# A change to a kernel

A Trainium2 kernel in raw Bass. Each change is traced through the code before it is run; then its result is given, and at the end why.

## The inputs

From the reference program:

~~~python
kernel_name = 'mk_early_fusion_d1_tok_img1024_r4_02913f'
~~~

The reference program's inputs, by name, type and shape:

~~~text
x: float32 [8, 256, 256, 3]
txt: float32 [8, 128, 256]
L0_tok_ccm: float32 [3, 3]
L0_tok_ccm_bias: float32 [3]
L0_tok_shifts: float32 [3, 16]
L0_tok_slopes: float32 [3, 16]
L0_tok_conv_w: float32 [3, 1]
L0_tok_conv_b: float32 [1]
L0_attn_W_DKV: float32 [256, 64]
L0_attn_W_UK: float32 [64, 256]
L0_attn_W_UV: float32 [64, 256]
L0_attn_W_UQ: float32 [256, 256]
L0_attn_W_O: float32 [256, 256]
L0_ffn_router_w: float32 [256, 8]
L0_ffn_w1: float32 [8, 256, 1024]
L0_ffn_w2: float32 [8, 1024, 256]
L0_ffn_bias: float32 [1, 1, 256]
~~~

## The kernel

This version passes the check below. Parts that the changes do not touch are left out, as marked.

~~~python
from contextlib import ExitStack
import numpy as np
import concourse.bass as bass
from concourse import mybir
F32 = mybir.dt.float32
F32R = mybir.dt.float32r
BF16 = mybir.dt.bfloat16
I32 = mybir.dt.int32
U32 = mybir.dt.uint32
ALU = mybir.AluOpType
ACT = mybir.ActivationFunctionType
AX_X = mybir.AxisListType.X
P = 128
B = 8
NT = 3
T = NT * P
DIM = 256
KC = DIM // P
LAT = 64
HEADS = 16
HD = DIM // HEADS
HALF = HEADS // 2
CH = 3
PTS = 16
E = 8
TOPK = 2
FFN = 1024
FC = FFN // P
TILES = B * NT
CAP = TILES * P // E
CT = CAP // P
SLOTS = TOPK * E * CAP
EPS = 1e-5
SCALE = 1.0 / np.sqrt(HD)
MASKED = -1.0e30
Q_PARTS = (0, 0, 0, 1, 1, 2)
K_PARTS = (0, 1, 2, 0, 1, 0)
MROW = len(Q_PARTS) * HD
MPARTS = 2
SROWS = MROW + MPARTS
GH = 4
BANK_TILES = ((0, 2), (1,))
NW = KC * FFN
TOKENS = B * T
OUT_ROWS = TOKENS + P
ROW = DIM + 4
ROUTER_STEPS = 29
RANK_STEP = 14
FAR = float(1 << 20)
NPRM = 9 + 3 + 48 + 48 + 3 + 1 + DIM
MAT_UK = KC * P + KC * DIM
MAT_WO = MAT_UK + 2 * DIM
NMAT = MAT_WO + KC * DIM + KC * E
def rows_to_all(ap, n):
    return bass.AP(tensor=ap.tensor, offset=ap.offset, ap=[[0, P], [1, n]])
def build(nc, x, txt, params, mats, w1, w2, out):
    slot_rows = nc.dram_tensor("slot_rows", [SLOTS, ROW], F32, kind="Internal").ap()
    with ExitStack() as ctx:
        def sb(name, shape, dt=F32, where=None):
            return (where or ctx).enter_context(nc.sbuf_tensor(name, shape, dt))
        banks = [ctx.enter_context(nc.psum_tensor(f"bank{i}", [P, 512], F32)) for i in range(2)]
        s_bank = ctx.enter_context(nc.psum_tensor("s_bank", [P, 3, 512], F32))
        t_bank = ctx.enter_context(nc.psum_tensor("t_bank", [P, 3, 512], F32))
        ident = sb("ident", [P, P])
        wr = [sb(f"wr{i}", [P, NW]) for i in range(2)]
        w_in = [ctx.enter_context(nc.semaphore(f"w_in{i}")) for i in range(2)]
        sent = [ctx.enter_context(nc.semaphore(f"sent{q}")) for q in range(2)]
        sent_last = ctx.enter_context(nc.semaphore("sent_last"))
        res_out = ctx.enter_context(nc.semaphore("res_out"))
        common = (ident, banks, s_bank, t_bank, sb)
        routed = (sent, sent_last, res_out)
        front(nc, common, wr, w_in, routed, x, txt, params, mats, w1, w2, slot_rows, out)
        experts(nc, common, wr, w_in, routed, w1, w2, slot_rows, out)
def front(nc, common, wr, w_in, routed, x, txt, params, mats, w1, w2, slot_rows, out):
    ident, banks, s_bank, t_bank, sb = common
    sent, sent_last, res_out = routed
    IT = NT - 1
    W = DIM
    KE = TOPK * E
    NG = 2
    FIRST, LAST = -1, 2 * B + 4
    def live(b):
        return 0 <= b < B
    def turn_live(n):
        return 0 <= n < 2 * B
    def late(b):
        return 2 <= b < B
    with ExitStack() as own:
        def buf(name, shape, dt=F32):
            return sb(name, shape, dt, own)
        def sem(name):
            return own.enter_context(nc.semaphore(name))
        hid = buf("hid", [P, B, NT, DIM])
# ... lines 94 to 100 left out
        flag_i = buf("flag_i", [1, 1], I32)
        prm = buf("prm", [P, NPRM])
        bias = prm[:, NPRM - DIM:NPRM]
        ccm_t = prm[:, 0:9]
        cbias = prm[:, 9:12]
        shift_t = prm[:, 12:60]
        slope_t = prm[:, 60:108]
        conv_t = prm[:, 108:111]
        convb_t = prm[:, 111:112]
        curve_w = buf("curve_w", [P, CH * PTS])
        minus_s = buf("minus_s", [P, CH])
        warm = buf("warm", [P, NT])
        less = buf("less", [P, MPARTS * HALF * T // P], BF16)
        mat = buf("mat", [P, NMAT])
        dkv = mat[:, 0:KC * P].rearrange("p (c n) -> p c n", c=KC)
        uq = mat[:, KC * P:KC * P + KC * DIM].rearrange("p (c n) -> p c n", c=KC)
        uk = mat[:, MAT_UK:MAT_UK + DIM]
        uv = mat[:, MAT_UK + DIM:MAT_WO]
        wo = mat[:, MAT_WO:MAT_WO + KC * DIM].rearrange("p (c n) -> p c n", c=KC)
        rw = mat[:, MAT_WO + KC * DIM:NMAT].rearrange("p (c e) -> p c e", c=KC)
        xin = [wr[q][:, 0:CH * IT * W].rearrange("p (c j w) -> p c j w", j=IT, c=CH) for q in range(2)]
        acc = wr[0][:, IT * W * CH:NW].rearrange("p (j w) -> p j w", j=IT)
        g = buf("g", [P, CH, IT, W])
        r = buf("r", [P, CH, IT, W])
        stats = buf("stats", [P, NT, 6])
        mv = buf("mv", [P, NT, 2])
        ve = buf("ve", [P, NT])
        rstd = buf("rstd", [P, NT])
        xn = buf("xn", [P, NT, DIM])
        xnT = buf("xnT", [P, KC, T])
        ckvT = buf("ckvT", [P, T])
        part = [[buf(f"part{k}{i}", [P, T], BF16) for i in range(3)] for k in range(4)]
        qs = [[buf(f"qs{q}{h}", [SROWS, HALF, T], BF16) for h in range(2)] for q in range(2)]
        ks = [[buf(f"ks{q}{h}", [SROWS, HALF, T], BF16) for h in range(2)] for q in range(2)]
        vb = [buf(f"vb{q}", [P, NT, HEADS, 32]) for q in range(2)]
        mx = buf("mx", [P, NG, NT, GH])
        ms = buf("ms", [P, NG, NT, MPARTS, GH], BF16)
        mT = buf("mT", [MPARTS * GH, NG, T], BF16)
        pt = buf("pt", [P, 4, 2, 2 * T])
        cx = buf("cx", [P, NG, T])
        rs = buf("rs", [P, NG, NT, GH])
        cxn = [buf(f"cxn{q}", [P, NT, P]) for q in range(2)]
        cn = buf("cn", [P, KC, T])
        tri = buf("tri", [P, P], BF16)
        ones = buf("ones", [P, P], BF16)
        iota_i = buf("iota_i", [P, TOPK, E], I32)
        base_i = buf("base_i", [P, TOPK, E], I32)
        iota_e = buf("iota_e", [P, TOPK, E])
        base = buf("base", [P, TOPK, E])
        token = buf("token", [P, TILES + 1], I32)
        empty = buf("empty", [P, 1, ROW])
        stats2 = buf("stats2", [P, NT, 6])
        mv2 = buf("mv2", [P, NT, 2])
        ve2 = buf("ve2", [P, NT])
        rstd2 = buf("rstd2", [P, NT])
        row = [buf(f"row{q}", [P, NT, ROW]) for q in range(2)]
        rowT = buf("rowT", [P, KC, T])
        logits = buf("logits", [P, NT, E])
        top = buf("top", [P, NT, 8])
        top_i = buf("top_i", [P, NT, 8], U32)
        top_f = buf("top_f", [P, NT, TOPK])
        shifted = buf("shifted", [P, NT, E])
        expd = buf("expd", [P, NT, E])
        ssum = buf("ssum", [P, NT])
        rsum = buf("rsum", [P, NT])
        etop = buf("etop", [P, NT, TOPK])
        oh = buf("oh", [P, NT, TOPK, E])
        ohb = buf("ohb", [P, NT, KE], BF16)
        seen = buf("seen", [P, NT + 1, KE], BF16)
        pick = buf("pick", [P, NT, TOPK, E])
        ranked = buf("ranked", [P, NT, TOPK, E])
        rank = buf("rank", [P, NT, TOPK])
        first = buf("first", [P, NT, TOPK])
        full = buf("full", [P, NT, TOPK])
        slot_f = buf("slot_f", [P, NT, TOPK])
        slot_i = [buf(f"slot_i{q}", [P, NT, TOPK], I32) for q in range(2)]
        consts = sem("consts")
        masks = sem("masks")
        ones_made = sem("ones_made")
        minus_made = sem("minus_made")
        minus_in = sem("minus_in")
        curve_made = sem("curve_made")
        warm_made = sem("warm_made")
        stack_soft = sem("stack_soft")
        routes_ready = sem("routes_ready")
        prm_in = sem("prm_in")
        mats_in = sem("mats_in")
        rest_in = sem("rest_in")
        text_in = [sem(f"text_in{i}") for i in range(2)]
        x_in = [sem(f"x_in{q}") for q in range(2)]
        empty_made = sem("empty_made")
        zeroed = sem("zeroed")
        prepared = sem("prepared")
        shifts_made = sem("shifts_made")
        g_base = sem("g_base")
        g_step = sem("g_step")
        relu_done = sem("relu_done")
        acc_step = sem("acc_step")
        more_step = sem("more_step")
# ... lines 200 to 255 left out
        PIECES = 4
        def logit_bank(b):
            return C[:, T:T + NT * E] if b < B - 2 else s_bank[:, 0, 0:NT * E]
        def rank_bank(b):
            return C[:, T:T + NT * KE] if b < B - 2 else s_bank[:, 1, 0:NT * KE]
        def project_bank(b, k):
            return s_bank[:, 2, :] if b == B - 1 and k else M[0]
        def rows_bank(b, c):
            return M[1] if b == B - 1 and c else M[0]
        EARLY = 2
        EARLY_ORDER = (((0, 0), (1, 0), (2, 0), (0, 1), (1, 1), (3, 0), (0, 2), (1, 2), (2, 1), (3, 1), (2, 2), (3, 2)),
                       tuple((k, i) for half in ((0, 1), (2, 3)) for i in range(3) for k in half))
        EARLY_BANKS = (("s0", "s1", "s2", "t0"), (1, "C", 1, "C"))
        def bank_of(key):
            if key == "C":
                return C
            return M[key] if key in (0, 1) else (s_bank if key[0] == "s" else t_bank)[:, int(key[1]), :]
        def qk_step(b, k, stage):
            return 12 * b + (EARLY_ORDER[b].index((k, stage)) if b < EARLY else 3 * k + stage) + 1
        def part_made(b, k, stage):
            if b == 0:
                mine = [(kk, i) for kk, i in EARLY_ORDER[0] if kk % 2 == k % 2]
                return (part_dve if k % 2 else part_sb), mine.index((k, stage)) + 1
            return part_sb, qk_step(b, k, stage) - 6
        def part_key(b, k):
            return EARLY_BANKS[b][k] if b < EARLY else 1
        def stack_count(b, half):
            return 16 * (NL * (b + 1) - (len(K_PARTS) if half == 0 else 0))
        def stack(queue, b, k, stage, landed=None):
            half, s = k // 2, k % 2
            dst = (ks if s else qs)[b % 2][half]
            queue.wait_ge(*part_made(b, k, stage))
            if b >= 2 and stage == 0:
                queue.wait_ge(t_ready, 12 * (2 * (b - 2) + half + 1))
            for at, piece in enumerate(K_PARTS if s else Q_PARTS):
                if piece == stage:
                    queue.dma_start(dst[at:MROW:len(Q_PARTS)], part[k][stage][:, :]).then_inc(landed or stack_in[half], 16)
        block = own.enter_context(nc.Block())
        @block.sync
        def _(sp):
            def load_x(b):
                if b >= 2:
                    sp.wait_ge(g_step, 6 * (b - 2) + 6)
                sp.dma_start(xin[b % 2].rearrange("p c j w -> p (c j w)"), x[b]).then_inc(x_in[b % 2], 16)
            def empty_rows(i):
                if i == 0:
                    sp.wait_ge(empty_made, 3)
                    sp.dma_start(out[TOKENS:OUT_ROWS, :], empty[:, 0, 0:DIM]).then_inc(zeroed, 16)
                share = SLOTS // P // PIECES
                flat = slot_rows.rearrange("(a p) d -> p a d", p=P)
                sp.dma_start(flat[:, i * share:(i + 1) * share, :],
                             empty[:, :, :].to_broadcast([P, share, ROW])).then_inc(zeroed, 16)
            def store(b):
                if b < B - 1:
                    sp.wait_ge(res_done, b + 1)
                else:
                    sp.wait_ge(res_last, 1)
                sp.dma_start(out[b * T:(b + 1) * T, :].rearrange("(t p) d -> p t d", p=P),
                             hid[:, b, :, :]).then_inc(res_out, 16)
            load_x(0)
            sp.wait_ge(x_in[0], 16)
            sp.dma_start(mat[:, 0:MAT_WO], mats[:, 0:MAT_WO]).then_inc(mats_in, 16)
            load_x(1)
            sp.dma_start(mat[:, MAT_WO:NMAT], mats[:, MAT_WO:NMAT]).then_inc(rest_in, 16)
            sp.dma_start(hid[:, 1:B, NT - 1, :], txt[1:B].rearrange("b p d -> p b d")).then_inc(text_in[1], 16)
            load_x(2)
            for i in range(3):
                stack(sp, 0, 0, i)
            for i in range(3):
                for k in (2, 3):
                    stack(sp, 0, k, i)
            for n in range(FIRST, LAST):
                b = n // 2
                if n % 2 == 0:
                    if b + 1 == 1:
                        for i in range(3):
                            for k in (2, 3):
                                stack(sp, 1, k, i)
                    elif live(b + 1):
                        for i in range(3):
                            stack(sp, b + 1, 3, i)
                    if live(b + 2) and live(b + 4):
                        load_x(b + 4)
                    if live(b - 2):
                        store(b - 2)
                    if b + 2 == B:
                        sp.wait_ge(tok_done, B)
                        for i, w in enumerate(weight_layouts(w1, w2, 0)):
                            sp.dma_start(wr[i][:, :].rearrange("p (c f) -> p c f", f=w.shape[2]),
                                         w).then_inc(w_in[i], 16)
                else:
                    if b + 2 == 1:
                        for i in range(3):
                            for k in (0, 1):
                                stack(sp, 1, k, i)
                        load_x(3)
                    elif live(b + 2):
                        for k in range(3):
                            for i in range(3):
                                stack(sp, b + 2, k, i)
                if 0 <= n < PIECES:
                    empty_rows(n)
            for i in range(2):
                sp.wait_ge(w_in[i], 16)
            sp.wait_ge(zeroed, 16 * (PIECES + 1))
        @block.gpsimd
        def _(pool):
            pool.memset(ident[:, :], 0.0).then_inc(consts, 1)
            pool.memset(eps_t[:, :], EPS).then_inc(consts, 1)
            pool.memset(neg_half[:, :], -0.5).then_inc(consts, 1)
            pool.wait_ge(consts, 3)
            pool.affine_select(out=ident[:, :], in_=ident[:, :], compare_op=ALU.not_equal, fill=1.0, base=0,
                               pattern=[[-1, P]], channel_multiplier=1).then_inc(consts, 1)
            pool.wait_ge(consts, 4)
            pool.tensor_copy(ident_b[:, :], ident[:, :]).then_inc(consts, 1)
            pool.memset(less[:, :], -1.0).then_inc(minus_made, 1)
            pool.memset(minus_b[:, :], 0.0).then_inc(masks, 1)
            pool.memset(mask_q[:, :], 0.0).then_inc(masks, 1)
            pool.memset(mask_k[:, :], 0.0).then_inc(masks, 1)
            pool.wait_ge(masks, 3)
            pool.affine_select(out=minus_b[:, :], in_=minus_b[:, :], compare_op=ALU.not_equal, fill=-1.0, base=0,
                               pattern=[[-1, P]], channel_multiplier=1).then_inc(masks, 1)
            pool.affine_select(out=mask_q[:, :], in_=mask_q[:, :], compare_op=ALU.is_ge, fill=MASKED, base=0,
                               pattern=[[-1, P]], channel_multiplier=1).then_inc(masks, 1)
            pool.affine_select(out=mask_k[:, :], in_=mask_k[:, :], compare_op=ALU.is_ge, fill=MASKED, base=0,
                               pattern=[[1, P]], channel_multiplier=-1).then_inc(masks, 1)
            pool.wait_ge(prm_in, 16)
            pool.tensor_scalar(minus_s[:, :], shift_t.rearrange("p (c n) -> p c n", c=CH)[:, :, 0], -1.0, None,
                               ALU.mult).then_inc(shifts_made, 1)
            for c in range(CH):
                pool.tensor_scalar(curve_w[:, c * PTS:(c + 1) * PTS], slope_t[:, c * PTS:(c + 1) * PTS],
                                   conv_t[:, c:c + 1], None, ALU.mult).then_inc(curve_made, 1)
            pool.memset(empty[:, :, :], 0.0).then_inc(empty_made, 1)
            pool.iota(token[:, :], pattern=[[P, TILES + 1]], base=0, channel_multiplier=1).then_inc(empty_made, 1)
            pool.wait_ge(empty_made, 2)
            pool.tensor_copy(empty[:, 0, DIM:DIM + 1].bitcast(I32), token[:, TILES:TILES + 1]).then_inc(empty_made, 1)
            pool.wait_ge(empty_made, 3)
            for q in range(2):
                pool.memset(vb[q][:, :, :, HD:2 * HD], 1.0).then_inc(ones_made, 1)
            pool.wait_ge(ones_made, 2)
            def rstds(b):
                pool.wait_ge(var_done, NT * b + NT)
                pool.tensor_tensor(ve[:, :], mv[:, :, 1], eps_t[:, :], ALU.add).then_inc(ve_done, 1)
                pool.wait_ge(ve_done, b + 1)
                pool.tensor_tensor(rstd[:, :], ve[:, :], neg_half[:, :], ALU.pow).then_inc(rstd_done, 1)
            def rstds2(b):
                pool.wait_ge(var2_done, NT * b + NT)
                pool.tensor_tensor(ve2[:, :], mv2[:, :, 1], eps_t[:, :], ALU.add).then_inc(ve2_done, 1)
                pool.wait_ge(ve2_done, b + 1)
                pool.tensor_tensor(rstd2[:, :], ve2[:, :], neg_half[:, :], ALU.pow).then_inc(rstd2_done, 1)
            def residual(b):
                pool.wait_ge(row_done, (NT + 1) * b + NT + 1)
                pool.tensor_tensor(hid[:, b, :, :], hid[:, b, :, :],
                                   bias.rearrange("p (o d) -> p o d", o=1).to_broadcast([P, NT, DIM]),
                                   ALU.add).then_inc(res_done, 1)
            def send(b, i):
                q, (k, t) = b % 2, divmod(i, NT)
                pool.indirect_dma_start(
                    out=slot_rows, out_offset=bass.IndirectOffsetOnAxis(ap=slot_i[q][:, t, k:k + 1], axis=0),
                    in_=row[q][:, t, :], in_offset=None, bounds_check=SLOTS - 1,
                    oob_is_err=False).then_inc(sent_last if b == B - 1 and k else sent[q], 16)
            def paced(n, p):
                if turn_live(n):
                    pool.wait_ge(exp_done, 3 * (4 * n + p) + 1)
            rstds(0)
            pool.memset(tri[:, :], 1.0).then_inc(routes_ready, 1)
            pool.memset(ones[:, :], 1.0).then_inc(routes_ready, 1)
            pool.memset(seen[:, :, :], 0.0).then_inc(routes_ready, 1)
            pool.iota(iota_i[:, :, :], pattern=[[0, TOPK], [1, E]], base=0,
                      channel_multiplier=0).then_inc(routes_ready, 1)
            pool.iota(base_i[:, :, :], pattern=[[E * CAP, TOPK], [CAP, E]], base=0,
                      channel_multiplier=0).then_inc(routes_ready, 1)
            for q in range(2):
                pool.memset(row[q][:, :, DIM + 1 + TOPK:ROW], 0.0).then_inc(routes_ready, 1)
            pool.wait_ge(routes_ready, 7)
            pool.affine_select(out=tri[:, :], in_=tri[:, :], compare_op=ALU.is_gt, fill=0.0, base=0,
                               pattern=[[1, P]], channel_multiplier=-1).then_inc(routes_ready, 1)
            pool.tensor_copy(iota_e[:, :, :], iota_i[:, :, :]).then_inc(routes_ready, 1)
            pool.tensor_copy(base[:, :, :], base_i[:, :, :]).then_inc(routes_ready, 1)
            for i in range(3):
                stack(pool, 0, 1, i, stack_soft)
            rstds(1)
            for n in range(FIRST, LAST):
                b = n // 2
# ... lines 440 to 450 left out
                else:
                    if live(b - 1):
                        rstds2(b - 1)
                    if b == 2:
                        pool.wait_ge(zeroed, 16 * (PIECES + 1))
# ... lines 456 to 471 left out
        def _(pe):
# ... lines 473 to 558 left out
            def project(b, k):
# ... lines 560 to 562 left out
                for at, t in enumerate((0, 1) if k == 0 else (2,)):
                    for c in range(KC):
                        mm = pe.matmul(dst[:, at * DIM:(at + 1) * DIM], cn[:, c, t * P:(t + 1) * P], wo[:, c, :],
# ... lines 566 to 598 left out
            def token_values(b, i, bank):
                take(bank, v_sb, 2 * b + i + 1)
                for at, t in enumerate((0, 1) if i == 0 else (2,)):
                    mm = pe.matmul(M[bank][:, at * DIM:(at + 1) * DIM], ckvT[:, t * P:(t + 1) * P], uv[:, :],
# ... lines 603 to 612 left out
            def router(b):
# ... lines 614 to 616 left out
                for t in range(NT):
                    for c in range(KC):
                        mm = pe.matmul(dst[:, t * E:(t + 1) * E], rowT[:, c, t * P:(t + 1) * P], rw[:, c, :],
# ... lines 620 to 751 left out
        def _(act):
# ... lines 753 to 821 left out
            def token_values(b, i, bank):
# ... lines 823 to 825 left out
                tiles = slice(0, 2) if i == 0 else slice(2, 3)
                src = M[bank][:, 0:(2 - i) * DIM].rearrange("p (t h d) -> p t h d", h=HEADS, d=HD)
                act.activation(vb[b % 2][:, tiles, :, 0:HD], src, ACT.Copy).then_inc(v_sb, 1)
# ... lines 829 to 930 left out
        def _(dve):
# ... lines 932 to 957 left out
            def normalise(n, grp):
# ... lines 959 to 963 left out
                by = rs[:, grp, :, :].rearrange("p j (h o) -> p j h o", o=1).to_broadcast([P, NT, GH, HD])
                dve.tensor_tensor(dst, src, by, ALU.mult).then_inc(cxn_done, 1)
            def residual(b, k):
                dve.wait_ge(wo_ps, 2 * b + k + 1)
                tiles = slice(0, 2) if k == 0 else slice(2, 3)
                src = project_bank(b, k)[:, 0:(2 - k) * DIM].rearrange("p (t d) -> p t d", d=DIM)
                dve.tensor_tensor(hid[:, b, tiles, :], hid[:, b, tiles, :], src, ALU.add).then_inc(hid_add, 1)
            def colours(b, i):
# ... lines 972 to 976 left out
                dve.scalar_tensor_tensor(out=g[:, d, :, :], in0=xin[b % 2][:, c, :, :],
                                         scalar=ccm_t[:, c * CH + d:c * CH + d + 1], in1=g[:, d, :, :],
                                         op0=ALU.mult, op1=ALU.add).then_inc(g_step, 1)
            def curve(b, channels=range(CH)):
                for c in channels:
                    dve.wait_ge(relu_done, CH * b + c + 1)
                    if c == 0:
                        dve.tensor_scalar(acc, r[:, 0, :, :], curve_w[:, 0:1], convb_t[:, 0:1],
                                          ALU.mult, ALU.add).then_inc(acc_step, 1)
                    else:
                        dve.wait_ge(acc_step, CH * b + c)
                        dve.scalar_tensor_tensor(out=acc, in0=r[:, c, :, :],
                                                 scalar=curve_w[:, c * PTS:c * PTS + 1], in1=acc,
                                                 op0=ALU.mult, op1=ALU.add).then_inc(acc_step, 1)
            def curve_rest(b):
                dve.wait_ge(acc_step, CH * b + CH)
                dve.sem_inc(passed, 1)
                with dve.If(more_points):
                    with dve.Fori(1, PTS) as i:
# ... lines 996 to 999 left out
                        for c in range(CH):
                            dve.wait_ge(more_step, done + CH + c)
                            dve.scalar_tensor_tensor(out=acc, in0=r[:, c, :, :],
                                                     scalar=curve_w[:, bass.ds(c * PTS + i, 1)], in1=acc,
                                                     op0=ALU.mult, op1=ALU.add).then_inc(more_step, 1)
# ... lines 1005 to 1037 left out
            def scaled2(b):
# ... lines 1039 to 1042 left out
                for t in range(NT):
                    dve.tensor_scalar(row[q][:, t, 0:DIM], hid[:, b, t, :], mv2[:, t, 0:1], rstd2[:, t:t + 1],
                                      ALU.subtract, ALU.mult).then_inc(row_done, 1)
                dve.tensor_copy(row[q][:, :, DIM:DIM + 1].bitcast(I32),
                                token[:, NT * b:NT * b + NT].rearrange("p (t o) -> p t o", o=1)).then_inc(row_done, 1)
            def choose(b):
# ... lines 1049 to 1053 left out
                dve.tensor_tensor(shifted[:, :, :], logits[:, :, :], top[:, :, 0:1].to_broadcast([P, NT, E]),
# ... lines 1055 to 1063 left out
            def mark(b):
                dve.wait_ge(step, steps[0])
                then(dve.tensor_copy(top_f[:, :, :], top_i[:, :, 0:TOPK]))
                for c in range(TOPK):
                    then(dve.tensor_tensor(oh[:, :, c, :], iota_e[:, 0:1, :].to_broadcast([P, NT, E]),
                                           top_f[:, :, c:c + 1].to_broadcast([P, NT, E]), ALU.is_equal), c == 1)
                then(dve.tensor_copy(ohb[:, :, :], oh[:, :, :, :].rearrange("p t k e -> p t (k e)")))
                for t in range(NT):
                    ins = dve.tensor_tensor(seen[:, t + 1, :], seen[:, t, :], ohb[:, t, :], ALU.add)
# ... lines 1073 to 1076 left out
            def weigh(b):
                q = b % 2
                dve.wait_ge(gate_exp, b + 1)
                then(dve.tensor_reduce(ssum[:, :], expd[:, :, :], AX_X, ALU.add), False)
# ... lines 1081 to 1083 left out
                then(dve.tensor_reduce(etop[:, :, :], pick[:, :, :, :], AX_X, ALU.add))
                then(dve.tensor_tensor(row[q][:, :, DIM + 1:DIM + 1 + TOPK], etop[:, :, :],
                                       rsum[:, :].rearrange("p (t o) -> p t o", o=1).to_broadcast([P, NT, TOPK]),
                                       ALU.mult), False)
                for t in range(NT):
                    then(dve.tensor_tensor(pick[:, t, :, :], base[:, :, :], oh[:, t, :, :], ALU.mult), t == NT - 1)
                then(dve.tensor_reduce(first[:, :, :], pick[:, :, :, :], AX_X, ALU.add), False)
                dve.wait_ge(rank_ps, b + 1)
                then(dve.tensor_copy(seen[:, 0, :], seen[:, NT, :]), False)
            def place(b):
                q = b % 2
                then(dve.tensor_reduce(rank[:, :, :], ranked[:, :, :, :], AX_X, ALU.add))
                then(dve.tensor_scalar(full[:, :, :], rank[:, :, :], float(CAP), FAR, ALU.is_ge, ALU.mult), False)
                then(dve.tensor_tensor(slot_f[:, :, :], rank[:, :, :], first[:, :, :], ALU.add))
                then(dve.tensor_tensor(slot_f[:, :, :], slot_f[:, :, :], full[:, :, :], ALU.add))
# ... lines 1099 to 1108 left out
            def last_residual(b):
                dve.wait_ge(row_done, (NT + 1) * b + NT + 1)
                dve.tensor_tensor(hid[:, b, :, :], hid[:, b, :, :],
                                  bias.rearrange("p (o d) -> p o d", o=1).to_broadcast([P, NT, DIM]),
                                  ALU.add).then_inc(res_last, 1)
# ... lines 1114 to 1208 left out
def s_region(bank, j, i):
    w = (j + 1) * P
    if j == 2:
        return bank[:, i, 0:w], w
    if j == 1:
        return bank[:, 2, i * w:(i + 1) * w], w
    return bank[:, i, T:T + P], w
def pair_region(bank, j):
    w = (j + 1) * P
    if j == 2:
        return bank[:, 0:2, 0:w]
    if j == 1:
        return bank[:, 2, :].rearrange("p (i c) -> p i c", i=2)
    return bank[:, 0:2, T:T + P]
def weight_layouts(w1, w2, e):
    return w1[e].rearrange("(c p) f -> p c f", p=P), w2[e].rearrange("(c p) d -> p c d", p=P)
def experts(nc, common, wr, w_in, routed, w1, w2, slot_rows, out):
    ident, banks, s_bank, t_bank, sb = common
    sent, sent_last, res_out = routed
    U = TOPK * E
    NX = 4
    with ExitStack() as own:
        def buf(name, shape, dt=F32):
            return sb(name, shape, dt, own)
        def sem(name):
            return own.enter_context(nc.semaphore(name))
        wh = [[buf(f"wh{i}{q}", [P, NW], F32R) for q in range(2)] for i in range(2)]
        wl = [[buf(f"wl{i}{q}", [P, NW], F32R) for q in range(2)] for i in range(2)]
        xr = [buf(f"xr{i}", [P, CT, ROW]) for i in range(NX)]
        xh = [buf(f"xh{k}", [P, KC, CAP], F32R) for k in range(TOPK)]
        xl = [buf(f"xl{k}", [P, KC, CAP], F32R) for k in range(TOPK)]
        h = [buf(f"h{i}", [P, CAP]) for i in range(2)]
        hh = buf("hh", [P, FC, CAP], F32R)
        hl = buf("hl", [P, FC, CAP], F32R)
        yo = [buf(f"yo{k}", [P, CT, DIM]) for k in range(TOPK)]
        w_split = [sem(f"w_split{i}") for i in range(2)]
        w_first = [sem(f"w_first{i}") for i in range(2)]
        x_in = [sem(f"e_x_in{i}") for i in range(NX)]
        x_ps = sem("x_ps")
        xh_done = sem("xh_done")
        xl_done = sem("xl_done")
        w_high = [sem(f"w_high{i}") for i in range(2)]
        h_ps = sem("h_ps")
        gelu_done = sem("gelu_done")
# ... lines 1253 to 1259 stand in the diff
        y_banks = [banks[0][:, 0:DIM], banks[1][:, 0:DIM], s_bank[:, KC, 0:DIM]]
        ROWS_AT = 4
        PIECE = 256
        PIECES = [slice(at, at + PIECE) for at in range(0, NW, PIECE)]
        def steps(u):
            return FC * u
        def last_in_bank(u, f):
            if f >= NH:
                return steps(u) + f - NH
            return steps(u - 1) + max(g for g in range(FC) if g % NH == f % NH)
        block = own.enter_context(nc.Block())
        def rows_of(dram, u):
            return dram.rearrange("(s t p) d -> s p t d", t=CT, p=P)[(u % TOPK) * E + u // TOPK]
        @block.sync
        def _(sp):
            def load_rows(u):
                sp.dma_start(xr[u % NX][:, :, :], rows_of(slot_rows, u)).then_inc(x_in[u % NX], 16)
            def load_weights(e, i):
                w = weight_layouts(w1, w2, e)[i]
                sp.wait_ge(w_split[i], 2 * e)
                sp.dma_start(wr[i][:, :].rearrange("p (c f) -> p c f", f=w.shape[2]), w).then_inc(w_in[i], 16)
            sp.wait_ge(sent[0], 16 * (B // 2) * NT * TOPK)
            sp.wait_ge(sent[1], 16 * ((B // 2) * NT * TOPK - NT))
            load_rows(0)
            sp.wait_ge(sent_last, 16 * NT)
            for u in range(1, NX):
                load_rows(u)
            for i in range(2):
                load_weights(1, i)
            for u in range(U):
                i, e = u % 2, u // 2 + 2
# ... lines 1291 to 1297 stand in the diff
            def split(e, i):
                q = e % 2
                pool.wait_ge(w_in[i], 16 * (e + 1))
                if e >= 2:
                    if i == 0:
                        pool.wait_ge(h_ps, steps(TOPK * (e - 1)))
                    else:
                        pool.wait_ge(y_ps, CT * TOPK * (e - 1))
                for cols in PIECES:
                    pool.tensor_copy(wh[i][q][:, cols], wr[i][:, cols]).then_inc(w_high[i], 1)
                pool.wait_ge(w_high[i], len(PIECES) * e)
                for cols in PIECES:
                    m = pool.tensor_tensor(wl[i][q][:, cols], wr[i][:, cols], wh[i][q][:, cols].bitcast(F32),
# ... lines 1311 to 1327 stand in the diff
            split(1, 0)
            split(1, 1)
            for u in range(U):
                if u:
                    add_rows(u - 1)
                e = (u + 3) // 2
# ... lines 1334 to 1340 stand in the diff
                act.wait_ge(x_ps, u + 1)
                if u >= 2:
                    act.wait_ge(h_ps, steps(u - 1))
                act.activation(xh[u % TOPK][:, :, :], x_banks, ACT.Copy).then_inc(xh_done, 1)
            def hidden(u, f):
                at = steps(u) + f
                act.wait_ge(h_ps, at + 1)
                act.activation(hh[:, f, :], h_banks[f % NH], ACT.Gelu_apprx_tanh)
                if at >= 2:
                    act.wait_ge(hl_done, at - 1)
                act.activation(h[f % 2][:, :], h_banks[f % NH], ACT.Gelu_apprx_tanh).then_inc(gelu_done, 1)
# ... lines 1352 to 1358 stand in the diff
                                   scale=xr[u % NX][:, t, DIM + 1 + k:DIM + 2 + k]).then_inc(y_sb, 1)
            def first_high(i):
                act.wait_ge(w_in[i], 16)
                for half in range(2):
                    cols = slice(half * NW // 2, (half + 1) * NW // 2)
                    act.activation(wh[i][0][:, cols], wr[i][:, cols], ACT.Copy).then_inc(w_first[i], 1)
            first_high(0)
            rows(0)
            first_high(1)
            rows(1)
            for f in range(FC):
                hidden(0, f)
            for u in range(U):
                for f in range(FC):
                    if u + 1 < U and f < FC - 1:
                        hidden(u + 1, f)
                    if u + 2 < U and f == ROWS_AT:
                        rows(u + 2)
                results(u)
                if u + 1 < U:
                    hidden(u + 1, FC - 1)
        @block.vector
        def _(dve):
            def rows(u):
                dve.wait_ge(xh_done, u + 1)
                dve.tensor_tensor(xl[u % TOPK][:, :, :], x_banks, xh[u % TOPK][:, :, :].bitcast(F32),
                                  ALU.subtract).then_inc(xl_done, 1)
            def hidden(u, f):
                at = steps(u) + f
                dve.wait_ge(gelu_done, at + 1)
                dve.tensor_tensor(hl[:, f, :], h[f % 2][:, :], hh[:, f, :].bitcast(F32),
                                  ALU.subtract).then_inc(hl_done, 1)
            for half in range(2):
                cols = slice(half * NW // 2, (half + 1) * NW // 2)
                dve.wait_ge(w_first[0], half + 1)
                dve.tensor_tensor(wl[0][0][:, cols], wr[0][:, cols], wh[0][0][:, cols].bitcast(F32),
                                  ALU.subtract).then_inc(w_split[0], 1)
            rows(0)
            rows(1)
            for f in range(FC):
                hidden(0, f)
            for u in range(U):
                for f in range(FC):
                    if u + 1 < U:
                        hidden(u + 1, f)
                    if u + 2 < U and f == ROWS_AT:
                        rows(u + 2)
        @block.tensor
        def _(pe):
            def transpose_rows(u):
                rows = xr[u % NX]
                pe.wait_ge(x_in[u % NX], 16 * (u // NX + 1))
                if u:
                    pe.wait_ge(xl_done, u)
                for t in range(CT):
                    for c in range(KC):
                        m = pe.transpose(s_bank[:, c, t * P:(t + 1) * P], rows[:, t, c * P:(c + 1) * P], ident[:, :])
                m.then_inc(x_ps, 1)
            def hidden(u, f):
                q, k = (u // TOPK) % 2, u % TOPK
                w1h, w1l = (w[0][q][:, :].rearrange("p (c f) -> p c f", c=KC) for w in (wh, wl))
                cols = slice(f * P, (f + 1) * P)
                if f == 0:
                    pe.wait_ge(xl_done, u + 1)
                    pe.wait_ge(w_split[0], 2 * (u // TOPK) + 2)
                if last_in_bank(u, f) >= 0:
                    pe.wait_ge(gelu_done, last_in_bank(u, f) + 1)
                parts = [(w, xx, c) for c in range(KC) for w, xx in ((w1h, xh[k]), (w1h, xl[k]), (w1l, xh[k]))]
                for i, (w, xx, c) in enumerate(parts):
# ... lines 1428 to 1440 stand in the diff
                    for i, (hx, w) in enumerate(((hh, w2h), (hh, w2l), (hl, w2h))):
                        m = pe.matmul(y_banks[t], hx[:, f, rows], w[:, f, :], start=(f == 0 and i == 0),
                                      stop=(f == FC - 1 and i == 2))
                    if f == FC - 1:
                        m.then_inc(y_ps, 1)
            transpose_rows(0)
# ... lines 1447 to 1459 stand in the diff
        a = np.asarray(a)
        rows = KC * P
        wide = np.zeros((rows, cols or a.shape[1]), a.dtype)
        wide[:a.shape[0], :a.shape[1]] = a
        return wide.reshape(KC, P, -1).transpose(1, 0, 2).reshape(P, -1)
    def of(name):
        return np.asarray(inputs[f"L0_{name}"])
    x = np.asarray(inputs["x"]).reshape(B, NT - 1, P, DIM, CH).transpose(0, 2, 4, 1, 3).reshape(B, P, -1)
    params = np.concatenate([of(f"tok_{n}").ravel() for n in _TOK] + [of("ffn_bias").ravel()])
    def by_depth(a):
        return a.reshape(-1, 2, HALF, HD).transpose(0, 1, 3, 2).reshape(-1, DIM)
    up = np.zeros((P, 2 * DIM), x.dtype)
    up[:LAT] = np.concatenate([by_depth(of("attn_W_UK")), of("attn_W_UV")], axis=1)
    mats = np.concatenate([by_rows(of("attn_W_DKV"), P), by_rows(by_depth(of("attn_W_UQ"))), up, by_rows(of("attn_W_O")),
                           by_rows(of("ffn_router_w"))], axis=1)
    return {"x": x, "txt": inputs["txt"], "params": params, "mats": mats, "w1": of("ffn_w1"), "w2": of("ffn_w2")}
def kernel(**inputs):
    import concourse.bacc as _bacc
    from concourse.bass_utils import run_bass_kernel_spmd as _run
    nc = _bacc.Bacc("TRN2", target_bir_lowering=False, num_devices=1)
    arrays, args = {}, []
    for name, data in laid_out(inputs).items():
        a = np.ascontiguousarray(data)
        arrays[f"in_{name}"] = a
        args.append(nc.dram_tensor(f"in_{name}", a.shape, mybir.dt.from_np(a.dtype), kind="ExternalInput").ap())
    out = nc.dram_tensor("out", (OUT_ROWS, DIM), F32, kind="ExternalOutput").ap()
    build(nc, *args, out)
    return _run(nc, [arrays], core_ids=[0]).results[0]["out"][:TOKENS].reshape(B, T, DIM)
~~~

## The check

Each version is built for the chip and then run in the instruction-level simulator with its race detector on. The run must end, and the outputs must be finite and agree with the reference within bounds. A version can fail by a data race, a semaphore race, a deadlock, NaN or inf, wrong values, a read of memory that it has not written, or a refusal by the build. The simulator fills memory that was never written with NaN and refuses most reads of bytes that still belong to an earlier tile.

## Change 1, to the kernel above

~~~diff
--- before.py
+++ after.py
@@ -1253,7 +1253,7 @@
         hl_done = sem("hl_done")
         y_ps = sem("y_ps")
         y_sb = sem("y_sb")
-        added = sem("added")
+        added = [sem(f"added{k}") for k in range(TOPK)]
         h_banks = [t_bank[:, 0, 0:CAP], t_bank[:, 1, 0:CAP], t_bank[:, 2, 0:CAP]]
         NH = len(h_banks)
         x_banks = s_bank[:, 0:KC, 0:CAP]
@@ -1291,7 +1291,7 @@
                 if e < E:
                     load_weights(e, i)
                 if u + NX < U:
-                    sp.wait_ge(added, 16 * CT * (u + 1))
+                    sp.wait_ge(added[u % TOPK], 16 * CT * (u // TOPK + 1))
                     load_rows(u + NX)
         @block.gpsimd
         def _(pool):
@@ -1311,17 +1311,17 @@
                                            ALU.subtract)
                 m.then_inc(w_split[i], 2)
             def add_rows(u):
-                pool.wait_ge(y_sb, CT * (u + 1))
-                if u:
-                    pool.wait_ge(added, 16 * CT * u)
-                else:
+                for k in range(TOPK if u >= TOPK else 0):
+                    pool.wait_ge(added[k], 16 * CT * (u // TOPK))
+                if u == 0:
                     pool.wait_ge(res_out, 16 * B)
                 for t in range(CT):
+                    pool.wait_ge(y_sb, CT * u + t + 1)
                     pool.indirect_dma_start(
                         out=out, out_offset=bass.IndirectOffsetOnAxis(
                             ap=xr[u % NX][:, t, DIM:DIM + 1].bitcast(I32), axis=0),
                         in_=yo[u % TOPK][:, t, :], in_offset=None, bounds_check=OUT_ROWS - 1,
-                        compute_op=ALU.add).then_inc(added, 16)
+                        compute_op=ALU.add).then_inc(added[u % TOPK], 16)
             pool.wait_ge(w_first[1], 2)
             pool.tensor_tensor(wl[1][0][:, :], wr[1][:, :], wh[1][0][:, :].bitcast(F32),
                                ALU.subtract).then_inc(w_split[1], 2)
@@ -1334,7 +1334,8 @@
                 if u and e < E:
                     split(e, 1 - u % 2)
             add_rows(U - 1)
-            pool.wait_ge(added, 16 * CT * U)
+            for k in range(TOPK):
+                pool.wait_ge(added[k], 16 * CT * E)
         @block.scalar
         def _(act):
             def rows(u):
@@ -1352,7 +1353,7 @@
             def results(u):
                 k = u % TOPK
                 if u >= TOPK:
-                    act.wait_ge(added, 16 * CT * (u - 1))
+                    act.wait_ge(added[k], 16 * CT * (u // TOPK))
                 for t in range(CT):
                     act.wait_ge(y_ps, CT * u + t + 1)
                     act.activation(yo[k][:, t, :], y_banks[t], ACT.Copy,
@@ -1428,13 +1429,13 @@
                     m = pe.matmul(h_banks[f % NH], w[:, c, cols], xx[:, c, :], start=(i == 0),
                                   stop=(i == len(parts) - 1))
                 m.then_inc(h_ps, 1)
-            def result(u, f):
+            def result(u, f, tiles=range(CT)):
                 q = (u // TOPK) % 2
                 w2h, w2l = (w[1][q][:, :].rearrange("p (c d) -> p c d", c=FC) for w in (wh, wl))
                 if f == 0:
                     pe.wait_ge(w_split[1], 2 * (u // TOPK) + 2)
                 pe.wait_ge(hl_done, steps(u) + f + 1)
-                for t in range(CT):
+                for t in tiles:
                     rows = slice(t * P, (t + 1) * P)
                     if f == 0 and u:
                         pe.wait_ge(y_sb, CT * (u - 1) + t + 1)
@@ -1447,13 +1448,15 @@
             transpose_rows(1)
             for f in range(FC):
                 hidden(0, f)
-            for u in range(U):
+            for u in range(U - 1):
                 for f in range(FC):
                     result(u, f)
-                    if u + 1 < U:
-                        hidden(u + 1, f)
+                    hidden(u + 1, f)
                     if u + 2 < U and f == ROWS_AT:
                         transpose_rows(u + 2)
+            for t in range(CT):
+                for f in range(FC):
+                    result(U - 1, f, (t,))
 _TOK = ("ccm", "ccm_bias", "shifts", "slopes", "conv_w", "conv_b")
 def laid_out(inputs):
     def by_rows(a, cols=None):
~~~

### Trace

1. The hunks in order.
 - `added` becomes a list of two semaphores, one per k.
 - Sync: the wait before `load_rows(u + NX)` moves to `added[u % TOPK]` at `16 * CT * (u // TOPK + 1)`.
 - Pool `add_rows`: waits on both `added` only from u = 2, takes `y_sb` tile by tile, and increments `added[u % TOPK]`.
 - Pool tail: waits for both at `16 * CT * E`.
 - Scalar `results`: waits on `added[k]` before refilling `yo[k]`.
 - Tensor: `result` takes `tiles`; the last unit runs tile-outer after the loop, which is now `range(U - 1)`.

2. Constants. TILES = 24, CAP = 24·128/8 = 384, CT = 3, U = 16, E = 8, FC = 8, NX = 4. One unit's three DMAs add 48 to its semaphore. The even semaphore serves units 0, 2, …, 14 and the odd one 1, 3, …, 15. Each ends at 384, and `16 * CT * E` = 384, so the tail waits are reachable and cover every add. One more semaphore is a small growth. Every printed use of the old scalar `added` has been converted.

3. Can a wait on `added[k]` be met by the wrong increments? The Trainium skill warns that two DMAs in flight on one semaphore can fill each other's counts.
 - Unit 2 first passes `pool.wait_ge(added[k], 16 * CT * (u // TOPK))` with 48 for both k, so units 0 and 1 have landed before `added[0]` receives anything from unit 2.
 - Unit 3 waits for 48 on both, already true, and `added[1]` holds exactly unit 1's 48.
 - Unit 8 waits for 192 on both, which is units 0 to 7. Unit 15 waits for 336 on both, which is units 0 to 13.
 
 At most one unit's three DMAs are ever in flight per semaphore. Every wait asks for a whole number of units, so the three increments within a unit cannot satisfy it early.

4. `xr` reuse. Sync at u = 0 waits for `added[0]` ≥ 48 and then loads unit 4 into `xr[0]`; at u = 1 it waits for `added[1]` ≥ 48; at u = 11 for `added[1]` ≥ 288, which is units 1, 3, …, 11. Is every reader of the old rows finished? The add reads its indices from `xr[u % NX]`, and the full increment covers that. `results(u)` reads the scale column before incrementing `y_sb`, and the add waited for that. The transposes precede the hidden stage. The slot is free.

5. `yo` reuse. `results(2)` waits for `added[0]` ≥ 48 (unit 0). `results(15)` waits for `added[1]` ≥ 336 (units 1 to 13). So `yo[k]` is refilled only after the add that read it. Within a unit, `pool.wait_ge(y_sb, CT * u + t + 1)` comes before the DMA of tile t: unit 0 uses 1, 2, 3 and unit 15 uses 46, 47, 48. Scalar increments in t order on a strict FIFO queue, so value 3u+t+1 means tile t is written. The next Scalar write goes to another slice of `yo[k]`.

6. Units 2j and 2j+1 can now be in flight together, both accumulating into `out`. The skill warns that an accumulating DMA holds nothing between its read and its write, so a shared row could lose an addition. Can a token row be shared? `rows_of` selects `(u % TOPK) * E + u // TOPK`, so units 2j and 2j+1 are the first-choice and second-choice lists of the same expert j. The two entries of `top_i` for a token name different experts, so no token lies in both lists. Units of different experts can share a token, for example 1 and 2, and there the wait at each even u separates them. Real rows are safe.

7. Are the unfilled slots shared? `empty` carries index TOKENS + p from `token[:, TILES:TILES + 1]`. Two partly filled units of one expert can both name spare row TOKENS + p, with nothing ordering them. In value this is harmless: the `empty` rows are zero, so the scale column gives y = 0, and `kernel` cuts the output at `[:TOKENS]`. As a reported race it remains possible. The three DMAs of one unit were already unordered with one another in the earlier code, and their trailing empty slots can name the same spare rows when a list holds fewer than 256 entries. Whether these inputs filled a list that little is not printed, nor is how the detector treats accumulates through indices. This is a residual doubt, not a shown failure.

8. Base values. `res_out` ≥ 16·8 is still awaited at u == 0, before any add. Unit 1 follows in Pool program order, so its adds are also issued after the stores landed. The spare rows were covered by `zeroed`, awaited on Pool in the front stage.

9. The tensor tail. The loop covers u = 0 to 14, and `hidden(u + 1, f)` therefore reaches unit 15. `transpose_rows(u + 2)` runs for u = 0 to 13, as before. Then t = 0 runs f = 0 to 7, then t = 1, then t = 2.
 - At f == 0 each t waits for `y_sb` ≥ 42 + t + 1, so unit 14 has left that bank.
 - `start` is at f = 0, i = 0 and `stop` at f = 7, i = 2, per tile. The three outputs lie in `banks[0]`, `banks[1]` and `s_bank` bank 2, so no group clears another's bits.
 - `y_ps` rises to 46, 47, 48 in t order, exactly what `results(15)` awaits. Scalar may read `banks[0]` while Tensor writes `banks[1]`, which is a different bank.
 - `hh` and `hl` are re-read for each t, and no later unit overwrites them.

10. A cycle? `hidden(15, 7)` on Scalar follows `results(14)`, which needs `y_ps` from `result(14, 7)`; Tensor issues that before `hidden(15, 7)`. The tail's `y_sb` ≥ 43 to 45 come from `results(14)`, which needs `added[0]` ≥ 336, units 0 to 12, whose adds depend on nothing in the tail. Of the earlier adds, Pool at u = 15 needs only those of units 0 to 13. Sync waits on earlier adds. `split` still waits for `y_ps` at CT·2·(e−1), met by earlier units. Nothing closes a loop.

11. Weighing. Counts, reuse of `xr` and `yo`, banks and progress all close. The riskiest new access is the overlap of two units' accumulates into `out`, closed for real tokens by the same-expert pairing in `rows_of` and the even-u wait. The spare rows leave a smaller chance of a reported data race. The forecast is a pass.

Verdict before the run: it passes the check (chance of passing: 80 in 100).

### Result

The version failed with a data race.

~~~text
RaceCondition: Single-core race (core 0)
READ(out) without proper synchronization with prior op WRITE(out) that updates added0 to 240, but this READ only waited on added0 >= 192. Both are SDMA packets (numbered per (queue, engine) ring, over the whole run, in the order their producers registered them): prior is packet #80 on SWDGE queue 0 (qPoolDynamic) engine 10; current is packet #83 on SWDGE queue 0 (qPoolDynamic) engine 10: same ring (engine 10), but no packet from #80 up to (not including) #83 carries DMB, and a bit on the later packet itself orders nothing before it. Remedy: DMB on the earlier packet (or one between them) if th [cut]
Prior Instruction I-8350 :  PL DMACopy out=[dt.float32@out_set:[[256, 3200], [1, 256]]] in=[dt.float32@yo0_set+512:[[768, 128], [1, 256]], dt.int32@xr0_set+776:[[780, 128], [1, 1]], R[Pool_val_3199_8348]] queue=qPoolDynamic mode=Copy oob_is_err=True cce_op=AluOpType.add single_packet=False ant_dge_precooked=False  update:S[added0]+=16
Current Instruction I-8383 :  PL DMACopy out=[dt.float32@out_set:[[256, 3200], [1, 256]]] in=[dt.float32@yo1_set+512:[[768, 128], [1, 256]], dt.int32@xr1_set+776:[[780, 128], [1, 1]], R[Pool_val_3199_8381]] queue=qPoolDynamic mode=Copy oob_is_err=True cce_op=AluOpType.add single_packet=False ant_dge_precooked=False  update:S[added1]+=16
~~~

## Trying a fix

Step 7 found it: 240 on `added0` is unit 8's last add, and the reader is unit 9's, tile 2 each, having waited only for 192. Both accumulate into spare rows named by `empty`. A repair must give each list its own spare rows, keeping the overlap.

~~~diff
--- before.py
+++ after.py
@@ -43,5 +43,5 @@
 NW = KC * FFN
 TOKENS = B * T
-OUT_ROWS = TOKENS + P
+OUT_ROWS = TOKENS + TOPK * P
 ROW = DIM + 4
 ROUTER_STEPS = 29
@@ -148,6 +148,6 @@
         iota_e = buf("iota_e", [P, TOPK, E])
         base = buf("base", [P, TOPK, E])
-        token = buf("token", [P, TILES + 1], I32)
-        empty = buf("empty", [P, 1, ROW])
+        token = buf("token", [P, TILES + TOPK], I32)
+        empty = buf("empty", [P, TOPK, ROW])
         stats2 = buf("stats2", [P, NT, 6])
         mv2 = buf("mv2", [P, NT, 2])
@@ -301,9 +301,11 @@
                 if i == 0:
                     sp.wait_ge(empty_made, 3)
-                    sp.dma_start(out[TOKENS:OUT_ROWS, :], empty[:, 0, 0:DIM]).then_inc(zeroed, 16)
+                    sp.dma_start(out[TOKENS:OUT_ROWS, :].rearrange("(k p) d -> p k d", p=P),
+                                 empty[:, :, 0:DIM]).then_inc(zeroed, 16)
                 share = SLOTS // P // PIECES
+                k = i * TOPK // PIECES
                 flat = slot_rows.rearrange("(a p) d -> p a d", p=P)
                 sp.dma_start(flat[:, i * share:(i + 1) * share, :],
-                             empty[:, :, :].to_broadcast([P, share, ROW])).then_inc(zeroed, 16)
+                             empty[:, k:k + 1, :].to_broadcast([P, share, ROW])).then_inc(zeroed, 16)
             def store(b):
                 if b < B - 1:
@@ -387,7 +389,8 @@
                                    conv_t[:, c:c + 1], None, ALU.mult).then_inc(curve_made, 1)
             pool.memset(empty[:, :, :], 0.0).then_inc(empty_made, 1)
-            pool.iota(token[:, :], pattern=[[P, TILES + 1]], base=0, channel_multiplier=1).then_inc(empty_made, 1)
+            pool.iota(token[:, :], pattern=[[P, TILES + TOPK]], base=0, channel_multiplier=1).then_inc(empty_made, 1)
             pool.wait_ge(empty_made, 2)
-            pool.tensor_copy(empty[:, 0, DIM:DIM + 1].bitcast(I32), token[:, TILES:TILES + 1]).then_inc(empty_made, 1)
+            pool.tensor_copy(empty[:, :, DIM:DIM + 1].bitcast(I32),
+                             token[:, TILES:TILES + TOPK].rearrange("p (k o) -> p k o", o=1)).then_inc(empty_made, 1)
             pool.wait_ge(empty_made, 3)
             for q in range(2):
~~~

Pieces 0 and 1 fill the first-choice lists, 2 and 3 the second, so units 2j and 2j+1 name disjoint spare rows. `zeroed` and `empty_made` keep their counts. `empty` and `token` grow by 1044 bytes per partition, which likely fits. Three tiles of one unit still share spare rows when a list has under 256 entries, as in the passing version. A race behind the first remains possible; a pass is likely. Chance of passing: 86 in 100.

The patched version passed the check.

The run bears out the cause: with every wait left as it was, separate spare rows for the two lists remove the overlap, a cure that keeps the concurrency. It was not run on a chip. It costs 128 rows of `out` and 1044 bytes per partition. "A repair must" is too strong: ordering the two units would also end the race, though it gives up the overlap, and the patch itself gives one set of spare rows to each choice, not to each list. "Three tiles" is too many at 256: below 256 entries tiles 1 and 2 of one unit still share spare rows, and tile 0 joins them only below 128. With such a list the patched version still has that unordered pair.

## Why change 1 failed

To the race detector, accumulates that nothing orders may not share a row, zeros included. Within one ring a later packet's read after an earlier packet's write is unordered, and the Trainium skill's DMA page says an accumulate can lose another's write. Before the change, `pool.wait_ge(added, 16 * CT * u)` ordered the units. Here every such addend is zero onto zeroed rows cut off by `[:TOKENS]`, so only the checker objects.

The trace in hindsight. Step 7 found the right rows and then let them go. Its "In value this is harmless" is true but does not bear on the check, which fails an unordered pair as a data race whatever the values are.

Its comfort from precedent, "already unordered with one another in the earlier code", assumed equal conditions. Two tiles of one unit meet on a spare row only if a list has fewer than 256 entries. Two lists of one expert meet as soon as both have fewer than 384, so the new overlap is far easier to reach.

The printed sizes show this: each choice places 3072 tokens into 8 × 384 = 3072 slots, so any unequal routing leaves some list short. One expert short in both lists is enough. The routing itself is not printed, but the reported race between units 8 and 9, with the patch that removes it, points to expert 4 as such a case.

Step 11 carried the error into a pass. The counts in steps 2 to 5, 9 and 10 hold on a recount, and step 6 is right for real tokens: the patched version leaves their pairing and every wait alone, and passes.

To carry over. When a change lets two accumulating scatters run together, check the padding indices as well as the real ones: a shared dummy row is an unordered access to the race detector even if every value added to it is zero.
